# A change to a kernel

A Trainium2 kernel in Tile. Each change is traced through the code before it is run; then its result is given, and at the end why.

## The inputs

From the reference program:

~~~python
kernel_name = 'mk_prb_d4_jaxref_r8_f3f353'
~~~

The reference program's inputs, by name, type and shape:

~~~text
L0_attn_x: float32 [4, 256, 512]
L0_attn_wq: float32 [512, 512]
L0_attn_wk: float32 [512, 512]
L0_attn_wv: float32 [512, 512]
L0_attn_wo: float32 [512, 512]
L0_ffn_gate_qweight: int32 [64, 1376]
L0_ffn_gate_scales: float16 [4, 1376]
L0_ffn_gate_zeros: int32 [4, 172]
L0_ffn_up_qweight: int32 [64, 1376]
L0_ffn_up_scales: float16 [4, 1376]
L0_ffn_up_zeros: int32 [4, 172]
L0_ffn_down_qweight: int32 [172, 512]
L0_ffn_down_scales: float16 [11, 512]
L0_ffn_down_zeros: int32 [11, 64]
L1_attn_bv_q: float32 [4, 128]
L1_attn_bv_k: float32 [4, 128]
L1_attn_bv_v: float32 [4, 128]
L1_ffn_W: float32 [512, 512]
L1_ffn_b: float32 [512]
L1_ffn_A: float32 [64, 512]
L1_ffn_B: float32 [512, 64]
L1_ffn_gate_w: float32 [4, 512]
L1_ffn_gate_b: float32 [4]
L2_attn_Wqkv: float32 [6144, 512]
L2_attn_Wo: float32 [512, 4096]
L2_ffn_W_base: float32 [512, 512]
L2_ffn_b_base: float32 [512]
L2_ffn_A_w: float32 [16, 512]
L2_ffn_B_w: float32 [512, 16]
L2_ffn_router_w: float32 [8, 512]
L2_ffn_cores: float32 [8, 16, 16]
L3_attn_Wq: float32 [4096, 512]
L3_attn_bq: float32 [4096]
L3_attn_Wk: float32 [1024, 512]
L3_attn_bk: float32 [1024]
L3_attn_Wv: float32 [1024, 512]
L3_attn_bv: float32 [1024]
L3_attn_Wo: float32 [512, 4096]
L3_attn_M: float32 [8, 128, 128]
L3_attn_z: float32 [8, 128]
L3_ffn_weight_packed: int32 [131072]
L3_ffn_scale: float32 [512, 1]
L3_ffn_zero_point: float32 [512, 1]
L3_ffn_bias: float32 [512]
~~~

## The kernel

This version passes the check below. Parts that the changes do not touch are left out, as marked.

~~~python
from contextlib import ExitStack
import numpy as np
import concourse.bass as bass
import concourse.tile as tile
from concourse import mybir
from concourse.masks import make_identity, make_causal_mask
from concourse._compat import with_exitstack
F32 = mybir.dt.float32
F32R = mybir.dt.float32r
F16 = mybir.dt.float16
BF16 = mybir.dt.bfloat16
I32 = mybir.dt.int32
AF = mybir.ActivationFunctionType
ALU = mybir.AluOpType
AX = mybir.AxisListType
PSUM = bass.MemoryType.PSUM
P = 128
A = slice(None)
B, T, C = 4, 256, 512
NT = B * T // P
NC = C // P
NEG = -1e30
RING, RING2, RAW = 8, 8, 3
LOOKAHEAD0, FRING, ARING, HT, NIB, DQ, PACE, AHEAD = 2, 4, 4, 3, 1, 1, 1.15, 0
PACE1, PACE2, L1A, XT = 0.7, 0.5, 4, 1
KEEP = 0
LOOKAHEAD = 4
L0_PAIRS = 16
INTER, PACK = 1376, 8
NBLK = 11
STACK = 96
SWAP = [i ^ 8 for i in range(32)]
L1_HEADS = 4
MAX_R = 64
L2_GROUPS, L2_QH = 8, 4
RANK, EXPERTS = 16, 8
L3_HEADS, L3_G = 8, 4
ME = P + 1
@with_exitstack
def block_stack(ctx: ExitStack, tc: tile.TileContext, d: dict, out: bass.AP):
    nc = tc.nc
    const = ctx.enter_context(tc.tile_pool(name="const", bufs=1))
    small = ctx.enter_context(tc.tile_pool(name="small", bufs=4))
    lnp = ctx.enter_context(tc.tile_pool(name="lnp", bufs=2))
    psum = ctx.enter_context(tc.tile_pool(name="psum", bufs=1, space=PSUM))
    banks = {}
    def share(**counts):
        at0 = 0
        for use, n in counts.items():
            banks[use] = [f"bank{at0 + i}" for i in range(n)]
            at0 += n
        assert at0 <= 8
    def ps(use, shape, name):
        bank = banks[use].pop(0)
        banks[use].append(bank)
        return psum.tile(shape, F32, tag=bank, name=name)
    share(M=2, A=2, T=2, V=2)
    def bc(ap, axis, n):
        v = ap.unsqueeze(axis)
        shape = list(v.shape)
        shape[axis] = n
        return v.to_broadcast(shape)
    def load(pool, name, dtype=F32, eng=None, bufs=None):
        src = d[name]
        t = pool.tile(list(src.shape), dtype, tag=name, name=name + "_sb", bufs=bufs)
        (eng or nc.sync).dma_start(out=t, in_=src)
        return t
    def evac(i, dst, src):
        if True:
            nc.scalar.copy(dst, src)
        else:
            nc.vector.tensor_copy(dst, src)
    x_sb = const.tile([P, NT, C], F32, name="x_sb")
    att = ctx.enter_context(tc.tile_pool(name="att", bufs=1, space=bass.MemoryType.DRAM)).tile(
        [NT, P, C], F32, name="att_sum"
    )
    for t in range(NT):
        eng = nc.sync if t % 2 == 0 else nc.scalar
        eng.dma_start(out=x_sb[:, t, :], in_=d["x"][t * P : (t + 1) * P, :])
    xh = const.tile([P, NC, B * T], F32R, name="xh")
    xl = const.tile([P, NC, B * T], F32R, name="xl")
    ident = const.tile([P, P], F32, name="ident")
    make_identity(nc, ident)
    gmask = const.tile([P, 2 * P], F32, name="gmask")
    nc.gpsimd.memset(gmask[:, 0:P], 0.0)
    make_causal_mask(nc, gmask[:, P : 2 * P], -NEG)
    def low(eng, lo, src, hi):
        eng.tensor_tensor(lo, src, hi.bitcast(F32), ALU.subtract)
    def mm3(dst, a, b, start, stop):
        nc.tensor.matmul(dst, lhsT=a[0], rhs=b[1], start=start, stop=False)
        nc.tensor.matmul(dst, lhsT=a[1], rhs=b[0], start=False, stop=False)
        nc.tensor.matmul(dst, lhsT=a[0], rhs=b[0], start=False, stop=stop)
    def at(pair, *idx):
        return tuple(t[idx] for t in pair)
    ring = None
    def parts(src, name, pool=None):
        pool = pool or ring
        h = pool.tile(list(src.shape), F32R, tag="h", name=name + "_h")
        l = pool.tile(list(src.shape), F32R, tag="l", name=name + "_l")
        nc.scalar.copy(h, src)
        low(nc.gpsimd, l, src, h)
        return h, l
    def piece(src, name, pool=None, raws=None):
        raw = (raws or ring).tile(list(src.shape), F32, tag="raw", name=name + "_raw", bufs=RAW)
        nc.sync.dma_start(out=raw, in_=src)
        return parts(raw, name, pool)
    def summed(src, name, pool=None):
        raw = []
        for i in range(src.shape[1]):
            r = ring.tile([P, src.shape[2]], F32, tag="raw", name=f"{name}_raw{i}", bufs=RAW)
            nc.sync.dma_start(out=r, in_=src[:, i])
            raw.append(r)
            if i:
                nc.gpsimd.tensor_tensor(raw[0], raw[0], r, ALU.add)
        return parts(raw[0], name, pool)
    def inverse_root(var, n, name):
        of = lambda what, dtype=F32: small.tile([P, n], dtype, tag=what, name=f"{what}_{name}")
        v, h, y, t = of("v"), of("h"), of("y", I32), of("t")
        nc.vector.tensor_scalar(v, var, 1e-5, None, ALU.add)
        nc.vector.tensor_scalar(h, v, -0.5, None, ALU.mult)
        nc.vector.tensor_scalar(y, v.bitcast(I32), 1, None, ALU.logical_shift_right)
        nc.vector.tensor_scalar(y, y, -1.0, float(0x5F3759DF), ALU.mult, ALU.add)
        y = y.bitcast(F32)
# ... lines 124 to 128 left out
    def norm(ts, name, pattern_in=None, pattern_out=None, sizes=None, keep=None):
        n = len(ts)
        mv = small.tile([P, n, 2], F32, tag="mv", name=f"mv_{name}_{ts[0]}")
        for i, t in enumerate(ts):
            st = small.tile([P, 6], F32, tag="st", name=f"st_{name}_{t}")
            nc.vector.bn_stats(st, x_sb[:, t, :])
            nc.vector.bn_aggr(mv[:, i, :], st)
        rstd = inverse_root(mv[:, :, 1], n, f"{name}_{ts[0]}")
        for i, t in enumerate(ts):
            xn = lnp.tile([P, C], F32, tag="xn", name=f"xn_{name}_{t}")
            dst, src = xn, x_sb[:, t, :]
            if pattern_in:
                dst = xn.rearrange(pattern_out, **sizes)
# ... lines 142 to 144 left out
            )
            if keep is not None:
                keep(t, xn)
            tp = ps("T", [P, NC, P], f"lnT_{name}_{t}")
            for c in range(NC):
                nc.tensor.transpose(tp[:, c, :], xn[:, c * P : (c + 1) * P], ident)
            cols = slice(t * P, (t + 1) * P)
            nc.scalar.copy(xh[:, :, cols], tp)
            low(nc.vector, xl[:, :, cols], tp, xh[:, :, cols])
    def softmax(smp, s):
        nm = small.tile([P, 2, 2], F32, tag="nm", name="nm")
        sums = small.tile([P, 2, 2], F32, tag="sums", name="sums")
        p = smp.tile([P, 2, 3 * P], F32, tag="p", name="p")
        for i in range(2):
            for k, (of, m) in enumerate(((slice(0, P), gmask[:, P : 2 * P]), (slice(P, 3 * P), gmask))):
                n = nm[:, i, k : k + 1]
                nc.vector.tensor_tensor_reduce(s[i][:, of], s[i][:, of], m, 1.0, 3e38, ALU.add, ALU.min, n)
            for k, of in enumerate((slice(0, P), slice(P, 3 * P))):
                n = nm[:, i, k : k + 1]
                nc.scalar.activation(
                    p[:, i, of], s[i][:, of], AF.Exp, bias=n, scale=-1.0, accum_out=sums[:, i, k : k + 1]
                )
        rs = small.tile([P, 2, 2], F32, tag="rs", name="rs")
        nc.vector.reciprocal(rs, sums)
        nc.gpsimd.tensor_tensor(p[:, :, 0:P], p[:, :, 0:P], bc(rs[:, :, 0], 2, P), ALU.mult)
        nc.gpsimd.tensor_tensor(p[:, :, P : 3 * P], p[:, :, P : 3 * P], bc(rs[:, :, 1], 2, 2 * P), ALU.mult)
        return p
    def transposed(p, i):
        t = ps("T", [P, 3 * P], "pT")
        for k in range(3):
            nc.tensor.transpose(t[:, k * P : (k + 1) * P], p[:, i, k * P : (k + 1) * P], ident)
        return t
    left, summed0 = set(), set()
    ready = []
    def attention_steps(ap, smp, dram, wring):
        rope = load(ap, "rope0", eng=nc.scalar)
        vs = {}
        kept = {}
        def weight(n, src, c, b):
            if b <= KEEP:
                w = piece(src, f"{n}_{b}_{c}", wring, wring)
                if b < KEEP:
                    return w
                kept[n, c] = []
                for part, k in zip(w, "hl"):
                    ram = dram.tile(list(src.shape), F32, name=f"{n}{k}_{c}_kept", bufs=1)
                    nc.sync.dma_start(out=ram, in_=part.bitcast(F32))
                    kept[n, c].append(ram)
                return w
            w = tuple(wring.tile(list(src.shape), F32R, tag=k, name=f"{n}{k}_{b}_{c}") for k in "hl")
            for part, ram in zip(w, kept[n, c]):
                nc.sync.dma_start(out=part.bitcast(F32), in_=ram)
            return w
        both = "p (k t) -> p k t"
        def values_of(b):
            wv = [weight("wv", d["wv"][:, c], c, b) for c in range(NC)]
            for t in (2 * b, 2 * b + 1):
                yield
                v = vs[t] = ap.tile([P, L0_PAIRS, 48], F32, tag="v", name=f"v_{t}", bufs=3)
                nc.gpsimd.memset(v[:, :, 16:32], 0.0)
                pv = ps("M", [P, C], f"pv_{t}")
                for c in range(NC):
                    mm3(pv, at((xh, xl), A, c, slice(t * P, (t + 1) * P)), wv[c], c == 0, c == NC - 1)
                pv4 = pv.rearrange("p (n e i) -> p n e i", e=2, i=16)
                nc.scalar.copy(v[:, :, 0:16], pv4[:, :, 0, :])
                nc.vector.tensor_copy(v[:, :, 32:48], pv4[:, :, 1, :])
        def project(b, blk, made):
            cols = slice(b * T, b * T + T)
            name = f"{b}_{blk}"
            pq = ps("M", [P, 2 * T], f"pq_{name}")
            pq2 = pq.rearrange(both, k=2)
            for qk, n in enumerate(("wq", "wk")):
                w = weight(n, d[n][blk], blk, b)
                for c in range(NC):
                    mm3(pq2[:, qk], at(w, A, c), at((xh, xl), A, c, cols), c == 0, c == NC - 1)
            qc = ap.tile([P, 2 * T], F32, tag="qc", name=f"qc_{name}", bufs=1)
            qs = ap.tile([P, 2 * T], F32, tag="qs", name=f"qs_{name}", bufs=1)
            nc.vector.stream_shuffle(qs, pq, SWAP)
            for qk in range(2):
                for to, src, r in ((qc, pq2, 0), (qs, qs.rearrange(both, k=2), 1)):
                    nc.vector.scalar_tensor_tensor(
                        to.rearrange(both, k=2)[:, qk], src[:, qk], (-0.25, 1.0)[qk], rope[:, r, :], ALU.mult, ALU.mult
                    )
            yield
            nc.vector.tensor_tensor(qc, qc, qs, ALU.add)
            split = ap.tile([P, 3, 2, T], BF16, tag="split", name=f"split_{name}", bufs=1)
            flat = split.rearrange("p i k t -> p i (k t)")
            nc.scalar.copy(flat[:, 0], qc)
            nc.vector.tensor_tensor(qc, qc, flat[:, 0], ALU.subtract)
            nc.scalar.copy(flat[:, 1], qc)
            nc.gpsimd.tensor_tensor(flat[:, 2], qc, flat[:, 1], ALU.subtract)
            ram = dram.tile([6, P, 2, T], BF16, tag="ram", name=f"ram_{name}")
            for i, (at0, n) in enumerate(((0, 3), (3, 2), (5, 1))):
                for qk in range(2):
                    src = split[:, 0:n, qk] if qk else bc(split[:, i, qk], 1, n)
                    nc.sync.dma_start(out=ram[at0 : at0 + n, :, qk].rearrange("k p t -> p k t"), in_=src)
            stack = ap.tile([STACK, 8, 2, T], BF16, tag="stack", name=f"stack_{name}", bufs=2)
            nc.sync.dma_start(out=stack, in_=ram.rearrange("i (e h) k t -> (i e) h k t", h=8))
            made.append(stack)
        def scores(stack, b, n):
            s = []
            for e in range(2):
                s.append(ps("A", [P, 3 * P], f"s_{b}_{n}_{e}"))
                h = 2 * (n % 4) + e
                for i, of, m in ((0, 0, P), (P, P, 2 * P)):
                    nc.tensor.matmul(
                        s[e][:, of : of + m],
                        lhsT=stack[:, h, 0, i : i + P],
                        rhs=stack[:, h, 1, 0:m],
                        start=True,
                        stop=True,
                    )
            return softmax(smp, s)
        av = [None]
        oT = {}
        def values(b, n, p):
            q = smp.tile([P, 2, 3 * P], F32, tag="q", name=f"q_{b}_{n}", bufs=2)
# ... lines 262 to 266 left out
            o = av[0][32 * i : 32 * i + 32]
            for k, (of, src) in enumerate(((slice(0, T), slice(0, T)), (slice(P, T), slice(T, 3 * P)))):
                for e in range(2):
                    w = vs[2 * b + k][:, n, 16 * e : 16 * e + 32]
                    nc.tensor.matmul(
                        o[:, of], lhsT=w, rhs=q[:, e, src], start=k == 0 and e == 0, stop=k == 1 and e == 1
                    )
            if i == 3:
                to = tuple(ap.tile([P, T], F32R, tag="oT" + k, name=f"oT{k}_{b}_{blk}", bufs=5) for k in "hl")
                nc.scalar.copy(to[0], av[0])
                low(nc.vector, to[1], av[0], to[0])
                oT[blk] = to
        def outputs(b):
            wo = [weight("wo", d["wo"][:, c], c, b) for c in range(NC)]
            of = [oT[c] for c in range(NC)]
            for i in range(2):
                t = 2 * b + i
                y = ap.tile([P, C], F32, tag="y", name=f"y_{t}", bufs=2)
                nc.sync.dma_start(out=y, in_=d["x"][t * P : (t + 1) * P, :])
                po = ps("M", [P, C], f"po_{t}")
                for c in range(NC):
                    mm3(po, at(of[c], A, slice(i * P, i * P + P)), wo[c], c == 0, c == NC - 1)
                nc.vector.tensor_tensor(y, y, po, ALU.add)
                if b in summed0:
                    nc.gpsimd.tensor_tensor(x_sb[:, t, :], x_sb[:, t, :], y, ALU.add)
                else:
                    nc.sync.dma_start(out=att[t], in_=y)
                    left.add(t)
                if i and b in summed0:
                    ready.append(b)
                yield 2.6
        pending = []
        def drain(most):
            while len(pending) > most:
                b, n, p = pending.pop(0)
                values(b, n, p)
                yield 1.1
                if n == L0_PAIRS - 1:
                    yield from outputs(b)
        def steps(b, blk, made):
            if blk == NC:
                b, blk = b + 1, 0
            if b < B:
                yield from project(b, blk, made)
                yield
                if blk == 0:
                    yield from values_of(b)
        u = []
        for _ in steps(0, 0, u):
            yield 2.6
        for b in range(B):
            for blk in range(NC):
                after = []
                ahead = steps(b, blk + 1, after)
                for n in range(4 * blk, 4 * blk + 4):
                    pending.append((b, n, scores(u[0], b, n)))
                    yield 0.4
                    yield from drain(LOOKAHEAD0)
                    if next(ahead, 1) is None:
                        yield 2.0
                for _ in ahead:
                    yield 2.0
                u = after
        yield from drain(0)
    def nibbles(pool, src, shift, shape, name, bufs=None):
        q = pool.tile(shape, I32, tag="nib", name=name, bufs=bufs)
        nc.vector.tensor_scalar(
            q, src, shift, 15, ALU.logical_shift_right, ALU.bitwise_and
        )
        return q
    def unpack(dst, src):
        for j in range(PACK):
            nc.vector.tensor_scalar(dst[:, :, j], src, 4 * j, 15, ALU.logical_shift_right, ALU.bitwise_and)
    class Feed:
        def __init__(self, pool, wring, dram):
            self.pool, self.ring = pool, wring
            self.raw = {}
            one = lambda n, dtype: load(pool, n, dtype, bufs=1)
            s, z = one("gu_s", F16), one("gu_z", I32)
            zi = pool.tile([*z.shape, PACK], I32, tag="nib", name="gu_zi", bufs=NIB, padded_shape=[32, C // PACK, PACK])
            unpack(zi, z)
            zp = pool.tile(list(s.shape), F32, tag="deq", name="gu_zp", padded_shape=[32, C])
            nc.vector.scalar_tensor_tensor(zp, zi.rearrange("p r j -> p (r j)"), 1.0, s, ALU.add, ALU.mult)
            self.zp = dram.tile([2, 4, NBLK * P], F32, name="gu_zp_ram", bufs=1)
            nc.sync.dma_start(out=self.zp.rearrange("m g (a n) -> (m g a) n", a=4), in_=zp)
            z = one("down_z", I32)
            zi = pool.tile([*z.shape, PACK], I32, tag="nib", name="down_zi", bufs=NIB)
            unpack(zi, z)
            z1 = pool.tile([NBLK, C], BF16, tag="dz", name="down_z1", bufs=DQ)
            nc.vector.tensor_scalar(z1, zi.rearrange("p r j -> p (r j)"), 1, None, ALU.add)
            self.z1 = dram.tile([NBLK, C], BF16, name="down_z_ram", bufs=1)
            nc.sync.dma_start(out=self.z1, in_=z1)
            s = one("down_s", F16)
            self.s = pool.tile(list(s.shape), F32, name="down_s32", bufs=1)
            nc.vector.tensor_copy(self.s, s)
            self.shift = one("shift", I32)
        def load(self, i):
            n = P * min(3, NBLK - 3 * i)
            of = slice(3 * P * i, 3 * P * i + n)
            q = self.pool.tile([P, 2, n], I32, tag="q", name=f"gu_q_{i}", padded_shape=[P, 2, 3 * P])
            s = self.pool.tile([P, 2, n], F16, tag="s", name=f"gu_s_{i}", padded_shape=[P, 2, 3 * P])
            z = self.pool.tile([P, 2, n], F32, tag="z", name=f"gu_z_{i}", padded_shape=[P, 2, 3 * P])
            rows = d["gu_s"].rearrange("(m g a) n -> m g (a n)", m=2, g=4)
            for h in range(2):
                half = slice(64 * h, 64 * h + 64)
                nc.sync.dma_start(out=q[half], in_=d["gu_q"][:, :, of])
                for m in range(2):
                    nc.gpsimd.dma_start(out=s[half, m], in_=bc(rows[m, :, of], 1, 16))
                    nc.sync.dma_start(out=z[half, m], in_=bc(self.zp[m, :, of], 1, 16))
            top = q[64:128]
            nc.vector.tensor_scalar(top, top, 16, None, ALU.logical_shift_right)
            self.raw[i] = q, s, z
        def block(self, k):
            ws = []
            if k // 3 not in self.raw:
                self.load(k // 3)
            cols = slice(k % 3 * P, k % 3 * P + P)
            for m in range(2):
                q, s, z = at(self.raw[k // 3], A, m, cols)
                nib = self.pool.tile([P, NC, P], I32, tag="nib", name=f"{m}_n_{k}", bufs=NIB)
                for c in range(NC):
                    nc.vector.tensor_scalar(
                        nib[:, c, :], q, 4 * c, 15, ALU.logical_shift_right, ALU.bitwise_and
                    )
                t = self.pool.tile([P, NC, P], F32, tag="deq", name=f"{m}_w_{k}")
                nc.vector.tensor_tensor(t, nib, bc(s, 1, NC), ALU.mult)
                nc.gpsimd.tensor_tensor(t, t, bc(z, 1, NC), ALU.subtract)
                ws.append(parts(t, f"{m}_w_{k}", self.ring))
            return ws
        def down_block(self, k):
            q = self.pool.tile([P, C], I32, tag="dq", name=f"dq_{k}", bufs=DQ)
            nc.sync.dma_start(out=q, in_=bc(d["down_q"][16 * k : 16 * k + 16, :], 1, PACK))
            z = self.pool.tile([P, C], BF16, tag="dz", name=f"dz_{k}", bufs=DQ)
            nc.sync.dma_start(out=z, in_=bc(self.z1[k : k + 1, :], 1, P))
            nib = nibbles(self.pool, q, self.shift, [P, C], f"dn_{k}", NIB)
            w = self.pool.tile([P, C], F32R, tag="wd", name=f"wd_{k}")
            nc.vector.tensor_tensor(w, nib, z, ALU.subtract)
            return w
    def ffn_steps(pool, tmp, wring, dram):
        feed = Feed(pool, wring, dram)
        ahead = feed.block(0)
        acc = x_sb.rearrange("p t c -> p (t c)").rearrange("p (b c t) -> p b c t", b=B, c=NC)
        yield 0.1
        for k in range(NBLK):
            wg, wu = ahead
            wd = feed.down_block(k)
            if k + 1 < NBLK:
                ahead = feed.block(k + 1)
            hTs = []
            for half in range(2):
                cols = slice(half * 512, half * 512 + 512)
                pg = ps("F", [P, 512], f"pg_{k}_{half}")
                pu = ps("F", [P, 512], f"pu_{k}_{half}")
                for w, dst in ((wg, pg), (wu, pu)):
                    for c in range(NC):
                        mm3(dst, at(w, A, c), at((xh, xl), A, c, cols), c == 0, c == NC - 1)
                    yield 2.6
                sg = tmp.tile([P, 512], F32, tag="sg", name=f"sg_{k}_{half}")
                nc.scalar.activation(sg, pg, AF.Tanh, scale=0.5)
                nc.vector.scalar_tensor_tensor(sg, sg, 1.0, pg, ALU.add, ALU.mult)
                nc.vector.scalar_tensor_tensor(sg, sg, 0.5, pu, ALU.mult, ALU.mult)
                hT = tuple(tmp.tile([P, 512], F32R, tag="hT" + s, name=f"hT{s}_{k}_{half}", bufs=HT) for s in "hl")
                nc.scalar.copy(hT[0], sg)
                low(nc.gpsimd, hT[1], sg, hT[0])
                hTs.append(hT)
            for half in range(2):
                bs = slice(2 * half, 2 * half + 2)
                for c in range(NC):
# ... lines 435 to 441 left out
                    if k == 0:
                        nc.scalar.activation(to, po, AF.Identity, scale=s)
                    else:
                        nc.vector.scalar_tensor_tensor(to, po, s, to, ALU.mult, ALU.add)
                    if c % 2:
                        yield 0.9
                if k < NBLK - 1:
                    continue
                for b in (2 * half, 2 * half + 1):
                    sums = []
                    for t in (2 * b, 2 * b + 1):
# ... lines 453 to 455 left out
                        o16 = tmp.tile([P, C], F16, tag="o16", name=f"o16_{t}")
                        nc.scalar.copy(o16, tp.rearrange("p c i -> p (c i)"))
                        y = None
                        if t in left:
                            y = tmp.tile([P, C], F32, tag="sg", name=f"xa_{t}")
                            nc.sync.dma_start(out=y, in_=att[t])
                        sums.append((t, y, o16))
                    for t, y, o16 in sums:
                        if y is None:
                            nc.gpsimd.tensor_copy(x_sb[:, t, :], o16)
                        else:
                            nc.gpsimd.tensor_tensor(x_sb[:, t, :], y, o16, ALU.add)
                    summed0.add(b)
                    if 2 * b + 1 in left:
                        ready.append(b)
                    yield 0.9
    def signs(pool, w, mean, shape, name):
        hard = pool.tile(shape, F32, tag=name, name=name + "_hard")
        nc.vector.tensor_scalar(hard, w, 0.0, None, ALU.is_ge)
        nc.vector.tensor_scalar(hard, hard, 2.0, -1.0, ALU.mult, ALU.add)
        nc.vector.tensor_tensor(hard, hard, mean.to_broadcast(shape), ALU.mult)
        nc.vector.tensor_tensor(hard, hard, w, ALU.subtract)
        nc.vector.tensor_tensor(hard, hard, w, ALU.add)
        return hard
    class Layer1:
        def __init__(self, lp, sp, wring):
            self.lp, self.sp = lp, sp
            w = {n: load(lp, n) for n in ("rank", "bqk")}
            self.rank = w["rank"]
            self.gate_b = lp.tile([P, 4], F32, name="gate_b")
            nc.gpsimd.dma_start(out=self.gate_b, in_=bc(d["gate_b"], 0, P))
            bv = wring.tile([P, L1_HEADS, P], F32, tag="raw", name="bv", bufs=RAW)
            nc.gpsimd.dma_start(out=bv, in_=bc(d["bv"], 0, P))
            H = L1_HEADS
            full = lp.tile([P, P], F32, name="full")
            nc.gpsimd.memset(full, 1.0)
            mag = lp.tile([P, 2, H], F32, name="mag")
            nc.scalar.activation(mag, w["bqk"], AF.Abs)
            pm = ps("M", [P, 2, H], "alpha")
            nc.tensor.matmul(pm, lhsT=full, rhs=mag, start=True, stop=True)
            alpha = lp.tile([P, 2, H], F32, name="alpha_qk")
            nc.vector.tensor_scalar(alpha, pm, 1.0 / P, None, ALU.mult)
            qk = signs(lp, w["bqk"], alpha, [P, 2, H], "qk")
            self.bind = lp.tile([P, H], F32, name="bind")
            nc.vector.tensor_tensor(self.bind, qk[:, 0, :], qk[:, 1, :], ALU.mult)
            alpha_v = lp.tile([P, H, 1], F32, name="alpha_v")
            nc.vector.tensor_reduce(alpha_v[:, :, 0], bv, AX.X, ALU.add, apply_absolute_value=True)
            nc.vector.tensor_scalar(alpha_v, alpha_v, 1.0 / P, None, ALU.mult)
            vbind = signs(lp, bv, alpha_v, [P, H, P], "v").rearrange("p h d -> p (h d)")
            nc.vector.tensor_scalar(vbind, vbind, 0.5, None, ALU.mult)
            self.vbind = vbind
            b1 = wring.tile([MAX_R + 1, C], F32, tag="raw", name="b1", bufs=RAW)
            nc.sync.dma_start(out=b1[0:MAX_R, :], in_=d["b1_rank"])
            nc.sync.dma_start(out=b1[MAX_R : MAX_R + 1, :], in_=d["b1_bias"])
            self.b1 = tuple(lp.tile([MAX_R + 1, C], F32R, name="b1" + k) for k in "hl")
            nc.scalar.copy(self.b1[0], b1)
            low(nc.gpsimd, self.b1[1], b1, self.b1[0])
            self.w1 = [piece(d["w1"][:, c], f"w1_{c}", wring, wring) for c in range(NC)]
        def lowrank(self, g, xT):
            sp, n = self.sp, MAX_R + 4
            pr = ps("M", [P, 2, n], f"rank_{g}")
            for i in range(2):
                for c in range(NC):
                    nc.tensor.matmul(
                        pr[:, i, :],
                        lhsT=xT[:, c, i * P : (i + 1) * P],
                        rhs=self.rank[:, c, :],
                        start=c == 0,
                        stop=c == NC - 1,
                    )
            sc = sp.tile([P, 2, 4], F32, tag="sc", name=f"sc_{g}")
            nc.vector.tensor_tensor(sc, pr[:, :, MAX_R:n], bc(self.gate_b, 1, 2), ALU.add)
            pair = sp.tile([P, 2, 2], F32, tag="pair", name=f"pair_{g}")
            sc2 = sc.rearrange("p t (a b) -> p t a b", b=2)
            nc.vector.tensor_tensor(pair, sc2[:, :, :, 0], sc2[:, :, :, 1], ALU.max)
            most = sp.tile([P, 2, 2], F32, tag="most", name=f"most_{g}")
            nc.vector.tensor_tensor(most[:, :, 0], sc[:, :, 1], pair[:, :, 1], ALU.max)
            nc.vector.tensor_tensor(most[:, :, 1], sc[:, :, 2], pair[:, :, 0], ALU.max)
            keep = sp.tile([P, 3, 2], F32, tag="keep", name=f"keep_{g}")
            nc.vector.tensor_tensor(keep[:, 0, :], most[:, :, 0], sc[:, :, 0], ALU.is_gt)
            nc.vector.tensor_tensor(keep[:, 1, :], pair[:, :, 1], pair[:, :, 0], ALU.is_gt)
            nc.vector.tensor_tensor(keep[:, 2, :], sc[:, :, 3], most[:, :, 1], ALU.is_gt)
            lo = sp.tile([P, 2, MAX_R], F32, tag="low", name=f"low_{g}")
            nc.scalar.copy(lo[:, :, 0:8], pr[:, :, 0:8])
            for k in range(3):
                r = slice(8 << k, 16 << k)
                nc.vector.tensor_tensor(lo[:, :, r], pr[:, :, r], bc(keep[:, k, :], 2, 8 << k), ALU.mult)
            tp = ps("T", [MAX_R, 2, P], f"lowT_{g}")
            for i in range(2):
                nc.tensor.transpose(tp[:, i, :], lo[:, i, :], ident)
            flat = tp.rearrange("p t i -> p (t i)")
            lowT = tuple(sp.tile([MAX_R + 1, T], F32R, tag="lowT" + k, name=f"lowT{k}_{g}") for k in "hl")
            for k in range(2):
                nc.gpsimd.memset(lowT[k].bitcast(F32)[MAX_R : MAX_R + 1, :], 1.0 - k)
            to = at(lowT, slice(0, MAX_R))
            nc.scalar.copy(to[0], flat)
            low(nc.vector, to[1], flat, to[0])
            return lowT
        def scores(self, b, hp, xT):
            sp = self.sp
            qry = sp.tile([P, 2, T], F32, tag="qry", name=f"qry_{b}_{hp}")
            s0 = ps("A", [P, 2, 2 * P], f"l1s0_{b}_{hp}")
            s1 = ps("A", [P, 2, P], f"l1s1_{b}_{hp}")
# ... lines 559 to 561 left out
            for s, at0 in ((s0, 0), (s1, P)):
                for i in range(2):
                    nc.tensor.matmul(
                        s[:, i, :],
                        lhsT=xT[:, 2 * hp + i, at0 : at0 + P],
                        rhs=qry[:, i, at0:T],
                        start=True,
                        stop=True,
                    )
            a0 = sp.tile([P, 2, 2 * P], F32, tag="a0", name=f"a0_{b}_{hp}", bufs=L1A)
            a1 = sp.tile([P, 2, P], F32, tag="a1", name=f"a1_{b}_{hp}", bufs=L1A)
            for a, s in ((a0, s0), (a1, s1)):
                nc.scalar.activation(a, s, AF.Tanh, scale=2.0 * P**-0.5)
                nc.vector.tensor_scalar(a, a, 1.0, None, ALU.add)
                nc.gpsimd.affine_select(
                    out=a[:, :, 0:P],
                    in_=a[:, :, 0:P],
# ... lines 579 to 585 left out
        def steps(self, b):
            sp, H = self.sp, L1_HEADS
            val = {}
            def keep(t, xn):
                val[t] = sp.tile([P, C], F32, tag=f"val{t % 2}", name=f"val_{t}")
                nc.gpsimd.tensor_tensor(val[t], xn, self.vbind, ALU.mult)
            norm((2 * b, 2 * b + 1), "l1", keep=keep)
            yield 1.0
            cols = slice(b * T, (b + 1) * T)
            xT = sp.tile([P, NC, T], F32, tag="xT", name=f"xT_{b}", bufs=XT)
            nc.gpsimd.tensor_tensor(xT, xh[:, :, cols].bitcast(F32), xl[:, :, cols].bitcast(F32), ALU.add)
            lowT = self.lowrank(b, xT)
            yield 1.2
            a = []
            for hp in range(H // 2):
                a.append(self.scores(b, hp, xT))
                yield 1.3
            for tt in range(2):
                t = 2 * b + tt
                cols = slice(t * P, (t + 1) * P)
                po = ps("F", [P, C], f"l1o_{t}")
                for c in range(NC):
                    mm3(po, at((xh, xl), A, c, cols), self.w1[c], c == 0, False)
                mm3(po, at(lowT, A, slice(tt * P, tt * P + P)), self.b1, False, False)
                for h in range(H):
                    a0, a1 = a[h // 2]
                    o = po[:, h * P : (h + 1) * P]
                    f = slice(h * P, (h + 1) * P)
                    nc.tensor.matmul(
                        o,
                        lhsT=a0[:, h % 2, tt * P : (tt + 1) * P],
                        rhs=val[2 * b][:, f],
                        start=False,
                        stop=h == H - 1 and tt == 0,
                    )
                    if tt == 1:
                        nc.tensor.matmul(
                            o, lhsT=a1[:, h % 2, :], rhs=val[2 * b + 1][:, f], start=False, stop=h == H - 1
                        )
                nc.vector.tensor_tensor(x_sb[:, t, :], x_sb[:, t, :], po, ALU.add)
                yield 4.6
            norm((2 * b, 2 * b + 1), "l2")
            yield 1.0
    class Experts:
        def __init__(self, ep):
            self.ep = ep
            w = {n: load(ep, n) for n in ("ar", "cores", "bw")}
            self.b2 = ep.tile([P, C], F32, name="b2")
            nc.gpsimd.dma_start(out=self.b2, in_=bc(d["b2"], 0, P))
            ar = w["ar"]
            self.ar = tuple(ep.tile([P, NC, RANK + EXPERTS], F32R, name="ar" + k) for k in "hl")
            nc.scalar.copy(self.ar[0], ar)
            low(nc.gpsimd, self.ar[1], ar, self.ar[0])
            pc = ps("M", [P, C], "core_out")
            nc.tensor.matmul(pc, lhsT=w["cores"], rhs=w["bw"], start=True, stop=True)
            self.core = core = tuple(ep.tile([P, C], F32R, name="core" + k) for k in "hl")
            cw = ep.tile([P, C], F32, name="core_out_sb")
            nc.scalar.activation(cw, pc, AF.Copy, scale=32.0 / 16.0)
            nc.scalar.copy(core[0], cw)
            low(nc.gpsimd, core[1], cw, core[0])
            self.w2 = [piece(d["w2"][:, c], f"w2_{c}", ring2) for c in range(NC)]
        def steps(self, b):
            ep, n = self.ep, RANK + EXPERTS
            cols = slice(b * T, b * T + T)
            rt = ep.tile([n, T], F32, tag="rt", name=f"rt_{b}", bufs=2)
            pt = ps("M", [n, T], f"route_{b}")
            for c in range(NC):
                mm3(pt, at(self.ar, A, c), at((xh, xl), A, c, cols), c == 0, c == NC - 1)
            nc.scalar.copy(rt, pt)
            pr = ps("A", [P, 2, n], f"routeT_{b}")
            for t in range(2):
                nc.tensor.transpose(pr[:, t, :], rt[:, t * P : (t + 1) * P], ident[0:n, 0:n])
            probs = ep.tile([P, 2, EXPERTS], F32, tag="probs", name=f"probs_{b}", bufs=2)
            most = ep.tile([P, 2], F32, tag="most2", name=f"most2_{b}", bufs=2)
            nc.vector.tensor_reduce(most, pr[:, :, RANK:n], AX.X, ALU.max)
            nc.vector.tensor_tensor(probs, pr[:, :, RANK:n], bc(most, 2, EXPERTS), ALU.subtract)
            nc.scalar.activation(probs, probs, AF.Exp)
            nc.vector.tensor_reduce(most, probs, AX.X, ALU.add)
            nc.vector.reciprocal(most, most)
            nc.vector.tensor_tensor(probs, probs, bc(most, 2, EXPERTS), ALU.mult)
            tp = ps("T", [P, 2, P], f"zT_{b}")
            for i in range(2):
                t = 2 * b + i
                z = ep.tile([P, EXPERTS, RANK], F32, tag="z", name=f"z_{t}", bufs=2)
                nc.vector.tensor_tensor(
                    z, bc(pr[:, i, 0:RANK], 1, EXPERTS), bc(probs[:, i, :], 2, RANK), ALU.mult
                )
                nc.tensor.transpose(tp[:, i, :], z.rearrange("p e r -> p (e r)"), ident)
                nc.gpsimd.tensor_tensor(x_sb[:, t, :], x_sb[:, t, :], self.b2, ALU.add)
            flat = tp.rearrange("p t i -> p (t i)")
            zT = tuple(ep.tile([P, T], F32R, tag="zT" + k, name=f"zT{k}_{b}", bufs=2) for k in "hl")
            nc.scalar.copy(zT[0], flat)
            low(nc.vector, zT[1], flat, zT[0])
            yield 2.0
            for i in range(2):
                t = 2 * b + i
                cols = slice(t * P, (t + 1) * P)
                po = ps("M", [P, C], f"base2_{t}")
                for c in range(NC):
                    mm3(po, at((xh, xl), A, c, cols), self.w2[c], c == 0, False)
                mm3(po, at(zT, A, slice(i * P, i * P + P)), self.core, False, True)
                nc.vector.tensor_tensor(x_sb[:, t, :], x_sb[:, t, :], po, ALU.add)
                yield 3.2
    def layer2(last, done):
        with (
            tc.tile_pool(name="l2", bufs=1) as lp,
            tc.tile_pool(name="l2a", bufs=2) as ap,
            tc.tile_pool(name="l2s", bufs=2) as smp,
        ):
            rope = load(lp, "rope2")
            wqk, wv, wo = {}, {}, {}
            def weights(g, b):
                if b == 0:
                    wqk[g, NC] = piece(d["wk2"][g], f"wk_{g}")
                if b < 2:
                    for c in (2 * b, 2 * b + 1):
                        wqk[g, c] = piece(d["wq2"][g, :, c], f"wq_{g}_{c}")
                elif b == 2 and g % 2 == 0:
                    for c in (0, 2):
                        wv[g // 2, c] = piece(d["wv2"][g // 2, :, c : c + 2], f"wv_{g}_{c}", ring2)
                if b >= 2:
                    for h in (2 * b - 4, 2 * b - 3):
                        wo[g, h] = piece(d["wo2"][g, :, h], f"wo_{g}_{h}", ring2)
# ... lines 709 to 712 left out
            def project(g, b):
                cols = slice(b * T, (b + 1) * T)
                xs = [at((xh, xl), A, c, cols) for c in range(NC)]
                def rotated(src, tab, name):
                    n = src.shape[1]
                    t1 = ap.tile([P, n, T], F32, tag=name, name=name)
                    t2 = ap.tile([P, n, T], F32, tag="r2", name="r2")
                    cos, sin = (bc(rope[:, tab + k, :], 1, n) for k in range(2))
                    nc.vector.tensor_tensor(t1, src, cos, ALU.mult)
                    for to, of in ((slice(0, 64), slice(64, P)), (slice(64, P), slice(0, 64))):
                        nc.vector.tensor_tensor(t2[to], src[of], sin[of], ALU.mult)
                    nc.gpsimd.tensor_tensor(t1, t1, t2, ALU.add)
                    return t1
# ... lines 726 to 729 left out
                kh = ap.tile([P, T], F32R, tag="kh", name=f"kh_{g}_{b}")
                kl = ap.tile([P, T], F32R, tag="kl", name=f"kl_{g}_{b}")
                nc.scalar.copy(kh, k)
                low(nc.vector, kl, k, kh)
                if g % 2 == 0:
# ... lines 735 to 739 left out
                    vh = ap.tile([P, 2, 2 * P], F32R, tag="vh", name=f"vh_{g}_{b}", bufs=B)
                    vl = ap.tile([P, 2, 2 * P], F32R, tag="vl", name=f"vl_{g}_{b}", bufs=B)
# ... lines 742 to 745 left out
                for hp in range(2):
# ... lines 747 to 752 left out
                    qh = ap.tile([P, 2, P], F32R, tag=f"qh{hp}", name=f"qh_{g}_{b}_{hp}")
                    ql = ap.tile([P, 2, P], F32R, tag=f"ql{hp}", name=f"ql_{g}_{b}_{hp}")
# ... lines 755 to 758 left out
                o = tuple(ap.tile([P, L2_QH, T], F32R, tag="o" + s, name=f"o{s}_{g}_{b}") for s in "hl")
                return qs, k, (kh, kl), at(vals[b], A, A, slice(g % 2 * P, g % 2 * P + P)), o
            def scores(u, hp):
                qs, k, kk, _, _ = u
                q, qq = qs[hp]
                s = []
                for i in range(2):
                    s.append(ps("A", [P, 3 * P], "l2s"))
                    nc.tensor.matmul(s[i][:, 0:P], lhsT=q[:, i, 0:P], rhs=k[:, 0:P], start=True, stop=True)
                    mm3(s[i][:, P:], at(qq, A, i), kk, True, True)
                return softmax(smp, s)
            def values(g, b, u, hp, p):
                v, o = u[3], u[4]
                q = tuple(smp.tile([P, 2, 3 * P], F32R, tag="q" + k, name="q" + k) for k in "hl")
# ... lines 773 to 810 left out
    less = const.tile([P, NT], F32, name="less")
    def layer3_weights(b):
        for c in (2 * b, 2 * b + 1):
            for k in range(2):
                if (k, c % NC) not in wq3:
                    wq3[k, c % NC] = piece(d["wq3"][:, c % NC, 512 * k : 512 * k + 512], f"wq3_{k}_{c % NC}")
    def norm3(b):
        def keep(t, xn):
            nc.vector.tensor_reduce(less[:, t : t + 1], xn, AX.X, ALU.add, negate=True)
        norm(
            (2 * b, 2 * b + 1), "l3", "p (a i k) -> p a k i", "p (a k i) -> p a k i", dict(a=2, k=2), keep=keep
        )
    def layer3():
        share(A=2, M=3, T=2, V=1)
        with (
            tc.tile_pool(name="l3", bufs=1) as lp,
            tc.tile_pool(name="l3s", bufs=2) as sp,
        ):
# ... lines 829 to 831 left out
            for n in ("scale3", "zero3", "b3"):
                rows[n] = lp.tile([P, C], F32, name=n)
                nc.gpsimd.dma_start(out=rows[n], in_=bc(d[n], 0, P))
            w3 = lp.tile([P, NC, C], F32R, name="w3")
# ... lines 836 to 838 left out
            def query(half):
                cols = slice(half * 512, half * 512 + 512)
                sig = []
                for h in range(L3_HEADS):
# ... lines 843 to 851 left out
                    q = sp.tile([P, 512], F32, tag="q3", name=f"qb_{half}_{h}")
                    e = sp.tile([P, 512], F32, tag="e3", name=f"e_{half}_{h}")
                    sig.append(sp.tile([P, 512], F32, tag="sig", name=f"sig_{half}_{h}", bufs=12))
# ... lines 855 to 859 left out
            def base(t):
# ... lines 861 to 870 left out
                u = sp.tile([P, C], F32, tag="u3", name=f"u3_{t}")
# ... lines 872 to 875 left out
            def retrieved(t, sig):
                own = slice(t % 4 * P, t % 4 * P + P)
                rets = []
                for h0 in range(0, L3_HEADS, 3):
                    n = min(3, L3_HEADS - h0)
                    ret = sp.tile(
                        [P, n, P], F32, tag="ret", name=f"ret_{t}_{h0}", bufs=3, padded_shape=[P, 3, P]
                    )
                    rets += [ret[:, k, :] for k in range(n)]
                    pn = ps("A", [P, n, ME], f"num_{t}_{h0}")
                    for k in range(n):
                        nc.tensor.matmul(
                            pn[:, k, :], lhsT=sig[h0 + k][:, own], rhs=mz[:, h0 + k, :], start=True, stop=True
                        )
                    den = small.tile([P, n], F32, tag="den", name=f"den_{t}_{h0}")
# ... lines 891 to 893 left out
                retT = tuple(
                    sp.tile([P, L3_HEADS, P], F32R, tag="retT" + k, name=f"retT{k}_{t}") for k in "hl"
                )
                for g in range(2):
                    tp = ps("T", [P, 4, P], f"retT_{t}_{g}")
                    for k in range(4):
                        nc.tensor.transpose(tp[:, k, :], rets[4 * g + k], ident)
                    to = at(retT, A, slice(4 * g, 4 * g + 4))
                    nc.scalar.copy(to[0], tp)
                    low(nc.vector, to[1], tp, to[0])
                return retT
# ... lines 905 to 911 left out
            for t in range(NT):
                retT = retrieved(t, (first, second)[t // 4])
                po = ps("V", [P, C], f"o3_{t}")
                for h in range(L3_HEADS):
                    mm3(po, at(retT, A, h), wos[h], h == 0, h == L3_HEADS - 1)
                nc.vector.tensor_tensor(x_sb[:, t, :], x_sb[:, t, :], po, ALU.add)
                store(t)
    def store(t):
        nc.sync.dma_start(out=out[t * P : (t + 1) * P, :], in_=x_sb[:, t, :])
    for b in range(B):
        norm((2 * b, 2 * b + 1), "l0", "p (r h j) -> p j h r", "p (j h r) -> p j h r", dict(j=4, h=2))
    def interleave(main, other, pace):
        now = spent = 0.0
        for cost in main:
            spent += cost
            while now < spent * pace:
                more = next(other, None)
                if more is None:
                    break
                now += more
    def beside(main, other, pace):
        now = spent = 0.0
        for cost in other:
            now += cost
            while spent * pace < now:
                more = next(main, None)
                if more is None:
                    break
                spent += more
    with ExitStack() as late:
        with (
            tc.tile_pool(name="a0", bufs=2) as ap,
            tc.tile_pool(name="a0s", bufs=3) as smp,
            tc.tile_pool(name="a0d", bufs=2, space=bass.MemoryType.DRAM) as dram,
            tc.tile_pool(name="aring", bufs=ARING) as aring,
        ):
            share(F=1, M=2, A=2, T=2, V=1)
            attention = attention_steps(ap, smp, dram, aring)
            with (
                tc.tile_pool(name="feed", bufs=2) as feed,
                tc.tile_pool(name="f0", bufs=2) as f0,
                tc.tile_pool(name="fring", bufs=FRING) as fring,
                tc.tile_pool(name="fd", bufs=1, space=bass.MemoryType.DRAM) as fd,
            ):
                beside(attention, ffn_steps(feed, f0, fring, fd), PACE)
            layer1 = Layer1(
                late.enter_context(tc.tile_pool(name="l1", bufs=1, side="right")),
                late.enter_context(tc.tile_pool(name="l1s", bufs=2, side="right")),
                late.enter_context(tc.tile_pool(name="l1w", bufs=NC, side="right")),
            )
            normed = []
            def layer1_steps():
                active = []
                while ready or active:
                    if ready and len(active) < 2:
                        b = ready.pop(0)
                        active.append((b, layer1.steps(b)))
                    b, steps = active.pop(0)
                    cost = next(steps, None)
                    if cost is None:
                        normed.append(b)
                    else:
                        active.append((b, steps))
                        yield cost
            share(F=1, M=2, A=2, T=2, V=1)
            now = spent = 0.0
            steps = layer1_steps()
            for cost in attention:
                spent += cost
                while now < spent * PACE1:
                    more = next(steps, None)
                    if more is None:
                        steps = layer1_steps()
                        more = next(steps, None)
                    if more is None:
                        now = spent * PACE1
                        break
                    now += more
        share(F=2, M=2, A=2, T=2)
        ring = ctx.enter_context(tc.tile_pool(name="ring", bufs=RING))
        ring2 = ctx.enter_context(tc.tile_pool(name="ring2", bufs=RING2))
        with tc.tile_pool(name="l2e", bufs=1) as ep:
            experts = Experts(ep)
            def rest():
                yield from steps
                yield from layer1_steps()
            def experts_steps():
                while normed:
                    yield from experts.steps(normed.pop(0))
            interleave(rest(), experts_steps(), PACE2)
            for _ in experts_steps():
                pass
    layer2(layer3_weights, norm3)
    layer3()
def _rope(n, half):
    inv = (1.0 / 10000.0 ** (np.arange(half, dtype=np.float32) / np.float32(half))).astype(np.float32)
    ang = np.outer(inv, np.arange(n, dtype=np.float32)).astype(np.float32)
    return np.cos(ang), np.sin(ang)
def _constants():
# ... lines 1011 to 1015 left out
    c, s = np.tile(c, (2, 1)), np.concatenate([s, -s])
# ... lines 1017 to 1022 left out
def _chunked(w, order=None):
    if order is not None:
        w = w[order.reshape(-1)]
    return w.reshape(-1, P, w.shape[1]).transpose(1, 0, 2)
def _arrays(i):
# ... lines 1028 to 1035 left out
    a["wo"] = _chunked(i["L0_attn_wo"].T)
    pad = NBLK * P - INTER
    for n, key, to in (("q", "qweight", pad), ("s", "scales", pad), ("z", "zeros", pad // PACK)):
        w = [np.pad(i[f"L0_ffn_{m}_{key}"], ((0, 0), (0, to))) for m in ("gate", "up")]
        a["gu_" + n] = np.stack(w, 1) if n == "q" else np.stack(w).reshape(32, -1)
    a["down_q"] = np.pad(i["L0_ffn_down_qweight"], ((0, pad // PACK), (0, 0)))
    a["down_s"] = i["L0_ffn_down_scales"].reshape(NBLK, NC, P).transpose(2, 1, 0)
    a["down_z"] = i["L0_ffn_down_zeros"]
    a["w1"] = _chunked(i["L1_ffn_W"].T)
    a["rank"] = _chunked(np.concatenate([i["L1_ffn_A"], i["L1_ffn_gate_w"]]).T)
    a["b1_rank"] = i["L1_ffn_B"].T
# ... lines 1047 to 1075 left out
def kernel(**inputs):
# ... lines 1077 to 1080 left out
    d = {
        k: nc.dram_tensor(f"in_{k}", v.shape, mybir.dt.from_np(v.dtype), kind="ExternalInput").ap()
        for k, v in arrays.items()
    }
    out = nc.dram_tensor("out_x", (B * T, C), F32, kind="ExternalOutput").ap()
# ... lines 1086 to 1090 left out
~~~

## The check

Each version is built for the chip and then run in the instruction-level simulator with its race detector on. The run must end, and the outputs must be finite and agree with the reference within bounds. A version can fail by a data race, a semaphore race, a deadlock, NaN or inf, wrong values, a read of memory that it has not written, or a refusal by the build. The simulator fills memory that was never written with NaN and refuses most reads of bytes that still belong to an earlier tile. Tile gives a tile its slot at its first write; tiles of one tag take their slots in the order in which the code first writes them, while other ready work may be reordered; a deadlock over slots is found when the kernel is built.

## Change 1, to the kernel above

~~~diff
--- before.py
+++ after.py
@@ -21,8 +21,8 @@
 NC = C // P
 NEG = -1e30
 RING, RING2, RAW = 8, 8, 3
-LOOKAHEAD0, FRING, ARING, HT, NIB, DQ, PACE, AHEAD = 2, 4, 4, 3, 1, 1, 1.15, 0
-PACE1, PACE2, L1A, XT = 0.7, 0.5, 4, 1
+LOOKAHEAD0, FRING, ARING, HT, NIB, DQ, PACE, AHEAD = 2, 4, 4, 3, 1, 1, 1.0, 0
+PACE1, PACE2, L1A, XT, L1N = 0.3, 0.5, 4, 1, 1
 KEEP = 0
 LOOKAHEAD = 4
 L0_PAIRS = 16
@@ -462,7 +462,7 @@
                         sums.append((t, y, o16))
                     for t, y, o16 in sums:
                         if y is None:
-                            nc.gpsimd.tensor_copy(x_sb[:, t, :], o16)
+                            nc.scalar.copy(x_sb[:, t, :], o16)
                         else:
                             nc.gpsimd.tensor_tensor(x_sb[:, t, :], y, o16, ALU.add)
                     summed0.add(b)
@@ -479,7 +479,9 @@
         return hard
     class Layer1:
         def __init__(self, lp, sp, wring):
-            self.lp, self.sp = lp, sp
+            self.lp, self.sp, self.ring = lp, sp, wring
+        def load(self):
+            lp, wring = self.lp, self.ring
             w = {n: load(lp, n) for n in ("rank", "bqk")}
             self.rank = w["rank"]
             self.gate_b = lp.tile([P, 4], F32, name="gate_b")
@@ -504,13 +506,17 @@
             vbind = signs(lp, bv, alpha_v, [P, H, P], "v").rearrange("p h d -> p (h d)")
             nc.vector.tensor_scalar(vbind, vbind, 0.5, None, ALU.mult)
             self.vbind = vbind
+            yield 0.5
             b1 = wring.tile([MAX_R + 1, C], F32, tag="raw", name="b1", bufs=RAW)
             nc.sync.dma_start(out=b1[0:MAX_R, :], in_=d["b1_rank"])
             nc.sync.dma_start(out=b1[MAX_R : MAX_R + 1, :], in_=d["b1_bias"])
             self.b1 = tuple(lp.tile([MAX_R + 1, C], F32R, name="b1" + k) for k in "hl")
             nc.scalar.copy(self.b1[0], b1)
             low(nc.gpsimd, self.b1[1], b1, self.b1[0])
-            self.w1 = [piece(d["w1"][:, c], f"w1_{c}", wring, wring) for c in range(NC)]
+            self.w1 = []
+            for c in range(NC):
+                yield 0.5
+                self.w1.append(piece(d["w1"][:, c], f"w1_{c}", wring, wring))
         def lowrank(self, g, xT):
             sp, n = self.sp, MAX_R + 4
             pr = ps("M", [P, 2, n], f"rank_{g}")
@@ -963,7 +969,7 @@
             def layer1_steps():
                 active = []
                 while ready or active:
-                    if ready and len(active) < 2:
+                    if ready and len(active) < (2 if finished else L1N):
                         b = ready.pop(0)
                         active.append((b, layer1.steps(b)))
                     b, steps = active.pop(0)
@@ -975,7 +981,8 @@
                         yield cost
             share(F=1, M=2, A=2, T=2, V=1)
             now = spent = 0.0
-            steps = layer1_steps()
+            steps = layer1.load()
+            finished = False
             for cost in attention:
                 spent += cost
                 while now < spent * PACE1:
@@ -987,6 +994,7 @@
                         now = spent * PACE1
                         break
                     now += more
+        finished = True
         share(F=2, M=2, A=2, T=2)
         ring = ctx.enter_context(tc.tile_pool(name="ring", bufs=RING))
         ring2 = ctx.enter_context(tc.tile_pool(name="ring2", bufs=RING2))
~~~

### Trace

1. The diff, in order.
 - Constants: `PACE` 1.15 to 1.0, `PACE1` 0.7 to 0.3, new `L1N` = 1. These touch emission order.
 - `ffn_steps`: for `y is None`, `nc.gpsimd.tensor_copy(x_sb[:, t, :], o16)` becomes `nc.scalar.copy`.
 - `Layer1.__init__` only stores its pools; a generator `load` holds the old body, with one yield before `b1` and one before each `w1` piece (tags "raw", "h", "l"; one M bank for "alpha").
 - `layer1_steps`: limit `2 if finished else L1N`.
 - Driver: `steps = layer1.load()`, `finished = False`, later `finished = True`.

2. Names. Does `load(lp, n)` inside the method `load` find itself? Class names are not visible in a method body, so it resolves to the enclosing function `load(pool, name, ...)`. `finished` is a local of `block_stack` read by the nested generator. It is assigned before the first `next`, because a generator body does not run at creation and `steps` starts as `load()`. The local `steps` in `layer1_steps` hides the outer one only there.

3. Scalar copy. `o16` is F16 in SBUF and `x_sb` F32 in SBUF. The Trainium skill's ScalarE page lists a plain copy as work of that engine, computed in FP32, so the values equal the old ones. `x_sb` tiles 2b and 2b+1 alias `acc` of batch b. Both `o16` tiles are collected in `sums` before the second loop writes `x_sb`, so no write is emitted ahead of a read of the other half. The lines that make `tp` are left out, but the copy's position is unchanged. Tile tracks the read-before-write between engines. Scalar already waits for `tp` to make `o16`, so its new wait adds no cycle.

4. `PACE` 1.0. FFN cost is 0.1 + 11 × (4 × 2.6 + 4 × 0.9) + 4 × 0.9 = 157.7. Attention totals about 199. The loop of b=0 ends at 10.4 + 24 - 2.2 + 20 = 52.2, b=1 at 101.4, b=2 at 150.6. After b=3, n=0 and n=1, `spent` is 155.6. The FFN reaches `now` = 155.9 just before it sums batch 2, so attention takes one more step: `outputs(2)` with i=0, which writes `att[4]` and `left.add(4)`, then yields.

5. Does that straddle lose a term? The FFN then handles t=4 with 4 in `left`, so `y` is read from `att[4]` and added. For t=5, `y` is None and the scalar copy runs. `summed0.add(2)` follows, and 5 is not in `left`, so nothing is appended to `ready`. When `outputs(2)` resumes with i=1, `b in summed0` is true: it adds into `x_sb` tile 5 and appends 2 once. Each tile gets both terms, and `ready` gets each batch once. Batches 0 and 1 have all four tiles in `left`; batch 3 adds directly later.

6. `load` as a generator: who reads before it is written? Outside `load`, `self.vbind`, `self.bind`, `self.rank`, `self.gate_b`, `self.b1` and `self.w1` are read only in `steps`/`lowrank`/`scores`. The loop replaces `steps` by `layer1_steps()` only on `None`, which is after the fourth piece. The cost of `load` is 5 × 0.5 = 2.5. The rest of attention offers about 41 × 0.3 = 12, so it ends in time; if it did not, `rest()` does `yield from steps` first, which would finish it.

7. Slots in `load`. "raw" has 3 slots for `bv`, `b1` and w1_0 to w1_3. Each is consumed in its own section: `bv` by `alpha_v` and `signs`, with `hard` in `lp`; `b1` by `nc.scalar.copy` and `low`; the others by `parts`. "h" and "l" have NC = 4 slots for four live pieces. The bank of "alpha" is written and read with no yield between. Attention's M tiles `pq`, `pv` and `po` are also consumed before each yield, so no M bank is held across the new interleaving. The bank list is the same `share(F=1, M=2, A=2, T=2, V=1)` numbering.

8. Limit 1 in `layer1_steps`. Can `active.pop(0)` meet an empty list? If `active` is empty then `ready` is not, and 0 < 1 appends. With one batch active, the next batch's `xT` (XT=1) waits for matmuls emitted earlier, so no cycle.

9. The turn to limit 2 is the place for a deadlock. If batch b' emits `xT` and its first `scores` before batch b emits its second `scores`, both A banks go to b' first. Those matmuls need `xT` of b', which waits for b's last scores, queued behind them on the A banks. The question is whether the phases can align so. A joining batch is appended behind a batch that has at least one stage done, and the older one is popped first. With b at stage 1: b does stage 2 (xT), b' 1, b 3 (scores 0), b' 2 (xT'), b 4 (scores 1), b' 3. The last scores of b precede the first of b' on A. For b and b' a higher start stage is only safer.

10. By the costs, layer 1 gets about 9.7 during attention (stages 1.0, 1.2, 1.3, 1.3, 4.6, 4.6, 1.0), so batch 0 is at its output stages when `finished` turns true. Batch 1 joins behind it; batch 0 ends, and batch 2 joins behind batch 1 with stage 1 done: the offset of step 9 again. `val{t%2}`, "lowT" and "qry" have 2 slots, and `a0`/`a1` have 4 for two batches of two.

11. Experts. `normed` is probably empty at the first `next(other)`, so that generator ends at once and `interleave` only breaks. The following `for _ in experts_steps()` makes a fresh generator and handles every batch in `normed`. No batch is skipped; only overlap is lost. Were an experts step to land between xT' and b's last scores, it would take the other M and T bank from those of `lowrank`.

12. Overwriting of `xh`/`xl`. `norm(..., "l1")` for b writes columns of b only after b is in `ready`, thus after the FFN's last reads and attention's outputs of b in program order. The look-ahead `project` reads columns of later batches. Tile orders the rest.

13. Space: no tile grows and no pool gets more slots. The `x_sb` write by scalar, the turn to two active batches and the delayed loads are all closed. The riskiest new access is the A/`xT` order at the turn, closed by `active.append` behind the older batch and `active.pop(0)`. The forecast is a pass, with a remaining risk in slot cycles through left-out lines.

Verdict before the run: it passes the check (chance of passing: 86 in 100).

### Result

The version deadlocked.

~~~text
DeadlockException: Deadlock detected!
Tile v_7_4657 (needed by I-4658, InstMemset from kernel.py::204) is waiting for a slot of tag 'v' of pool 'a0' (bufs=3); all of that tag's slots are held by v_4_3276, v_5_3305, v_6_4624.
Tile y_6_5848 (needed by I-5849, InstDMACopy from kernel.py::285) is waiting for a slot of tag 'y' of pool 'a0' (bufs=2); all of that tag's slots are held by y_4_4870, y_5_4934.
Tile xa_2_4785 (needed by I-4786, InstDMACopy from kernel.py::461) is waiting for a slot of tag 'sg' of pool 'f0' (bufs=2); all of that tag's slots are held by xa_0_4765, xa_1_4774.
Tile dn_10_0_3_4714 (needed by I-4715, InstMatmult from kernel.py::437) is waiting for a slot of tag 'bank1' of pool 'psum' (bufs=1); all of that tag's slots are held by pv_7_4659.
Tile ffnT_2_4778 (needed by I-4779, InstMatmult from kernel.py::455) is waiting for a slot of tag 'bank5' of pool 'psum' (bufs=1); all of that tag's slots are held by ffnT_0_4758.
Tile ffnT_3_4787 (needed by I-4788, InstMatmult from kernel.py::455) is waiting for a slot of tag 'bank6' of pool 'psum' (bufs=1); all of that tag's slots are held by ffnT_1_4767.
Tile s_3_3_0_5056 (needed by I-5057, InstMatmult from kernel.py::250) is waiting for a slot of tag 'bank3' of pool 'psum' (bufs=1); all of that tag's slots are held by s_3_2_0_5013.
Tile s_3_3_1_5059 (needed by I-5060, InstMatmult from kernel.py::250) is waiting for a slot of tag 'bank4' of pool 'psum' (bufs=1); all of that tag's slots are held by s_3_2_1_5016.
Tile wqh_3_2_5187 (needed by I-5189, InstDMACopy from kernel.py::196) is waiting for a slot of tag 'h' of pool 'aring' (bufs=4); all of that tag's slots are held by woh_2_0_4854, woh_2_1_4858, woh_2_2_4862, woh_2_3_4866.
Tile wql_3_2_5188 (needed by I-5190, InstDMACopy from kernel.py::196) is waiting for a slot of tag 'l' of pool 'aring' (bufs=4); all of that tag's slots are held by wol_2_0_4855, wol_2_1_4859, wol_2_2_4863, wol_2_3_4867.
[cut]
~~~

## Trying a fix

The `v` line of the message says `v_7` waits on `v_4`, `v_5`, `v_6` (bufs=3). The last reader of `v_4` is `values(2, 15)`, but `values_of(3)` emits `v_7` while pairs 14 and 15 are pending. With `PACE` 1.0 the FFN emits `dn_10_0_3` and `ffnT_0` to `ffnT_3` between `v_7` and `values(2, 15)`. `dn_10_0_3` waits for bank1 behind `pv_7`, which waits for `v_7` to be filled. `ffnT_0` and `ffnT_1` hold bank5 and bank6 and need it, and `pT` of pair 15, likely made by `transposed` in the left-out lines, queues behind them. Step 7 missed this hold of `pv`. The repair must emit pair 15 before `v_7`, yet `outputs` after it, since `wv` fills all four `h`/`l` slots. A fourth `v` slot costs 3 KiB where little seems free.

~~~diff
--- before.py
+++ after.py
@@ -302,6 +302,4 @@
                 values(b, n, p)
                 yield 1.1
-                if n == L0_PAIRS - 1:
-                    yield from outputs(b)
         def steps(b, blk, made):
             if blk == NC:
@@ -325,6 +323,10 @@
                     if next(ahead, 1) is None:
                         yield 2.0
+                if blk == NC - 1:
+                    yield from drain(0)
                 for _ in ahead:
                     yield 2.0
+                if blk == NC - 1:
+                    yield from outputs(b)
                 u = after
         yield from drain(0)
~~~

Every reader of `v_4` now precedes `v_7`, so `pv_7` can drain whatever the FFN emits between; the same holds in every batch. `wo` follows the last use of `wv`, so the ring turns. No space is added. By the costs, `outputs(2)` now ends before the FFN sums batch 2, and layer 1 reaches the end of batch 0 before the limit becomes 2. The remaining risk is a slot cycle at that turn or in left-out lines. Chance of passing: 82 in 100.

The patched version passed the check.

The run confirms the order: pair 15 before `v_7`, `outputs` after it. The patched version was not run on a chip. It cures the fault and keeps the whole change, but gives up the overlap of pairs 14 and 15 with the next batch's first scores. "The repair must emit pair 15 before `v_7`" is too strong: a fourth `v` slot, if it fits, breaks the wait too; its space was only estimated. That `values` calls `transposed` is a guess at left-out lines. The try's "layer 1 reaches the end of batch 0" goes a little too far: by the printed costs both output tiles of batch 0 are emitted when attention ends, but its closing `norm(..., "l2")` is not.

## Why change 1 failed

The deciding rule, that slots of one tag are granted in code order, comes from the check's description. It follows here that `v_7` must not wait for a reader that queues, through the FFN's T tiles, behind the bank that `pv_7` holds until `v_7` is written. Before the change, `PACE` 1.15 let the FFN end near attention cost 137, before `v_7` was emitted at 150.6. That timing alone protected `bufs=3`.

On a chip. The build stops while the instructions are being ordered, so no program exists and nothing reaches a chip.

The trace in hindsight. Step 7 went wrong: "Attention's M tiles `pq`, `pv` and `po` are also consumed before each yield, so no M bank is held across the new interleaving." The copies are emitted before the yield, but being emitted is not being able to run.

Step 4 had the needed numbers, 150.6 and 157.7, but used them only for the `att`/`left` straddle. It did not place the last "v" tile, the last down blocks and batch 2's last `values` on that scale. With the printed costs, `bufs=3` and `LOOKAHEAD0` = 2 were enough to find the overlap in emission order. The lines that give the `dn` and `ffnT` tiles their banks are left out; the message shows them on bank1, bank5 and bank6, which are M and T banks by `share(F=1, M=2, A=2, T=2, V=1)`.

Step 13 left a risk of slot cycles only in the left-out lines, though tag "v" and its three slots are printed, and it ranked the A/`xT` order as the riskiest new access. The patch leaves that code alone and the patched version passed.

To carry over. When a pace constant shifts how two generators sharing PSUM banks interleave, find each tile whose slot frees only after later-emitted work, such as `v_7`, whose three slots are held by `v_4` to `v_6`. Then check which bank its producer holds and whether the other generator's new position needs that bank before the freeing work.
